# Startup order across the ACT and DVE queues (context preparation, weight split, first-tile work), and the order of the DMAs that fill the stacked value operand

A Trainium2 kernel in raw Bass, reviewed for correctness before it was run.

## The reference

~~~python
import numpy as np
import jax
import jax.numpy as jnp
def _softmax(x, axis=-1):
    return jax.nn.softmax(x, axis=axis)
def _gelu(x):
    return jax.nn.gelu(x, approximate=True)
def _silu(x):
    return jax.nn.silu(x)
def _sigmoid(x):
    return jax.nn.sigmoid(x)
def _layernorm(x, axis=-1, eps=1e-05):
    m = jnp.mean(x, axis=axis, keepdims=True)
    v = jnp.var(x, axis=axis, keepdims=True)
    return (x - m) / jnp.sqrt(v + eps)
def _scatter_add(tgt, idx, src, axis=0):
    return tgt.at[idx].add(src)
def _segment_sum(src, seg, n):
    return jax.ops.segment_sum(src, seg, n)
kernel_name = 'mk_flamingo_gated_d1_seqx_r2_99710b'
def setup_inputs(seed: int=0):
    np.random.seed(seed)
    _w = jnp.asarray
    def _rec_inputs():
        import jax
        import jax.numpy as jnp
        _rk = jax.random.key(seed)
        x = -0.000125 + 0.9999 * jax.random.normal(jax.random.fold_in(_rk, 1), (4, 2048, 512), jnp.float32)
        _lenS = 2048 - jax.random.randint(jax.random.fold_in(_rk, 7), (4,), 0, max(1, 2048 // 4) + 1, jnp.int32)
        _lenS2 = 77 - jax.random.randint(jax.random.fold_in(_rk, 8), (4,), 0, max(1, 77 // 4) + 1, jnp.int32)
        _ctx_1024P = jax.random.normal(jax.random.fold_in(_rk, 11), (4, 16, 512), jnp.float32)
        _ctx_1024c = jax.random.dirichlet(jax.random.fold_in(_rk, 511), 0.3 * jnp.ones((16,), jnp.float32), (4, 77))
        _ctx_1024t = jnp.einsum('bsk,bkd->bsd', _ctx_1024c, _ctx_1024P)
        _ctx_1024t = _ctx_1024t * jax.lax.rsqrt(jnp.mean(jnp.square(_ctx_1024t)) + 1e-12) * 0.953939
        ctx_1024 = 4.13588e-05 + 0.999923 * (_ctx_1024t + 0.3 * jax.random.normal(jax.random.fold_in(_rk, 611), (4, 77, 512), jnp.float32))
        _g = jax.random.normal(jax.random.fold_in(_rk, 9001), (2, 1), jnp.float32)
        _g = jnp.sign(_g) * jnp.maximum(jnp.abs(_g), 1.0) + (_g == 0) * 1.0
        g_xattn = _g[0]
        g_ffn = _g[1]
        return (x, ctx_1024, g_xattn, g_ffn)
    x, ctx_1024, g_xattn, g_ffn = _rec_inputs()
    def _L0_xattn_setup():
        import jax, jax.numpy as jnp
        import numpy as np
        key = jax.random.key(seed)
        k1, k2 = jax.random.split(key)
        hidden_states = jax.random.normal(k1, (8, 2048, 512), dtype=jnp.float32)
        visual_hidden_state = jax.random.normal(k2, (8, 512, 512), dtype=jnp.float32)
        return {'hidden_states': hidden_states, 'visual_hidden_state': visual_hidden_state}
    _L0_xattn_all = _L0_xattn_setup()
    _L0_xattn_in = {k: v for k, v in _L0_xattn_all.items() if k in ()}
    del _L0_xattn_all
    def _L0_ffn_setup():
        import jax, jax.numpy as jnp
        import numpy as np
        ALPHA = 1.0
        key = jax.random.key(seed)
        ks = jax.random.split(key, 7)
        B, S, IN, OUT = (8, 4096, 512, 512)
        RANK, DDIM, UDIM = (4, 100, 50)
        return {'hidden_states': jax.random.normal(ks[0], (B, S, IN), dtype=jnp.float32), 'W': jax.random.normal(ks[1], (OUT, IN), dtype=jnp.float32) * 0.02, 'b': jax.random.normal(ks[2], (OUT,), dtype=jnp.float32) * 0.02, 'lora_down': jax.random.normal(ks[3], (RANK, DDIM), dtype=jnp.float32) * 0.1, 'lora_up': jax.random.normal(ks[4], (UDIM, RANK), dtype=jnp.float32) * 0.1, 'down_aux': jax.random.normal(ks[5], (DDIM, IN), dtype=jnp.float32) * 0.03, 'up_aux': jax.random.normal(ks[6], (OUT, UDIM), dtype=jnp.float32) * 0.03}
    _L0_ffn_all = _L0_ffn_setup()
    _L0_ffn_in = {k: v for k, v in _L0_ffn_all.items() if k in ('W', 'b', 'lora_down', 'lora_up', 'down_aux', 'up_aux')}
    del _L0_ffn_all
    return {'x': x, 'ctx_1024': ctx_1024, 'g_xattn': g_xattn, 'g_ffn': g_ffn, 'L0_ffn_W': _L0_ffn_in['W'], 'L0_ffn_b': _L0_ffn_in['b'], 'L0_ffn_lora_down': _L0_ffn_in['lora_down'], 'L0_ffn_lora_up': _L0_ffn_in['lora_up'], 'L0_ffn_down_aux': _L0_ffn_in['down_aux'], 'L0_ffn_up_aux': _L0_ffn_in['up_aux']}
def reference(x, ctx_1024, g_xattn, g_ffn, L0_ffn_W, L0_ffn_b, L0_ffn_lora_down, L0_ffn_lora_up, L0_ffn_down_aux, L0_ffn_up_aux):
    import jax
    import jax.numpy as jnp
    def _L0_xattn_ref(hidden_states, visual_hidden_state):
        import jax, jax.numpy as jnp
        import numpy as np
        fusion_scores = jnp.einsum('bsd,bvd->bsv', hidden_states, visual_hidden_state)
        fusion_probs = jax.nn.softmax(fusion_scores, axis=-1)
        fusion_output = jnp.einsum('bsv,bvd->bsd', fusion_probs, visual_hidden_state)
        return fusion_output
    def _L0_ffn_ref(hidden_states, W, b, lora_down, lora_up, down_aux, up_aux):
        import jax, jax.numpy as jnp
        import numpy as np
        ALPHA = 1.0
        lilora_weight = up_aux @ (lora_up @ (lora_down @ down_aux))
        base = jnp.einsum('bsi,oi->bso', hidden_states, W) + b
        delta = jnp.einsum('bsi,oi->bso', hidden_states, lilora_weight)
        return base + ALPHA * delta
    x = x + jnp.tanh(g_xattn[0]) * _L0_xattn_ref(_layernorm(x, axis=-1), ctx_1024)
    x = x + jnp.tanh(g_ffn[0]) * _L0_ffn_ref(_layernorm(x, axis=-1), L0_ffn_W, L0_ffn_b, L0_ffn_lora_down, L0_ffn_lora_up, L0_ffn_down_aux, L0_ffn_up_aux)
    return x
_drawn_inputs = setup_inputs
def setup_inputs(seed=0):
    import zlib
    import numpy as np
    out = dict(_drawn_inputs(seed))
    spreads = {}
    factors = {'L0_ffn_b': 4.324,
     'L0_ffn_lora_down': 3.111,
     'L0_ffn_lora_up': 3.38,
     'L0_ffn_down_aux': 3.202,
     'L0_ffn_up_aux': 3.347}
    for name, (base, spread) in spreads.items():
        noise = np.random.default_rng([zlib.crc32(name.encode()), seed]).standard_normal(out[name].shape)
        drawn = base * np.exp(spread * noise) if base else spread * noise
        out[name] = jnp.asarray(drawn.astype(out[name].dtype))
    for name, factor in factors.items():
        out[name] = (out[name] * factor).astype(out[name].dtype)
    return out
~~~

## The kernel before

This version passed the check below.

~~~python
from contextlib import ExitStack
import concourse.bass as bass
from concourse import mybir
F32 = mybir.dt.float32
F32R = mybir.dt.float32r
ALU = mybir.AluOpType
ACT = mybir.ActivationFunctionType
AX = mybir.AxisListType
P = 128
EPS = 1e-5
XRING = 8
UNIT = 2
ORING = 4
def build_kernel(nc, x, ctx_in, W, b_gates, low_in, low_out, out):
    B, S, D = x.shape
    V = ctx_in.shape[1]
    LR = low_in.shape[1] - D
    U = low_out.shape[0]
    LQ = 32
    KC = D // P
    TB = S // P
    T = B * TB
    HB = XRING
    STATS, ROWS, CENTRE, TURN, PRODUCT, TAKE, SWITCH = HB, HB + 1, HB + 2, HB + 3, HB + 4, HB + 5, 2 * HB - 1
    H = D // 2
    VP = V + 1
    CUT = V - 32
    K2 = V + CUT
    assert TB == 2 * HB and 2 * K2 >= 3 * V and K2 <= P and D == 512
    x_units = x.rearrange("b (u p n) d -> (b u) p n d", p=P, n=UNIT)
    out_units = out.rearrange("b (u p n) d -> (b u) p n d", p=P, n=UNIT)
    with ExitStack() as stack:
        def sb(name, shape, dt=F32):
            return stack.enter_context(nc.sbuf_tensor(name, shape, dt))
        def ps(name, shape, dt=F32):
            return stack.enter_context(nc.psum_tensor(name, shape, dt))
        def sem(name):
            return stack.enter_context(nc.semaphore(name))
        ident = sb("ident", [P, P])
        b_row = sb("b_row", [P, D + 2])
        tg = sb("tg", [P, 2])
        half_neg = sb("half_neg", [P, 1])
        eps = sb("eps", [P, 1])
        bias_g = sb("bias_g", [P, D])
        low_in_sb = sb("low_in_sb", [low_in.shape[0], LR + D])
        low_out_sb = sb("low_out_sb", [U, LR + D])
        up_st = sb("up_st", [LR, D], F32R)
        dn_st = sb("dn_st", [LR, D], F32R)
        dn_bn = sb("dn_bn", [LR, 6])
        dn_mv = sb("dn_mv", [LR, 2])
        w_rows = sb("w_rows", [P, KC, D])
        w_cent = sb("w_cent", [P, KC, D])
        w_bn = sb("w_bn", [P, 2, 6])
        w_mv = sb("w_mv", [P, 2, 2])
        w_nmean = sb("w_nmean", [P, 2])
        wc = sb("wc", [P, KC, 2, D + VP], F32R)
        c_rows = sb("c_rows", [V, D])
        c_bn = sb("c_bn", [V, 6])
        c_mv = sb("c_mv", [V, 2])
        c_cent = sb("c_cent", [V, D])
        ct = sb("ct", [P, 2, KC, V], F32R)
        v_hi = sb("v_hi", [V, 2 * D], F32R)
        v_lo = sb("v_lo", [V, 2 * D], F32R)
        stacks = sb("stacks", [K2, 2, 2, 2 * D], F32R)
        x_sb = sb("x_sb", [P, XRING, D])
        xT = sb("xT", [P, 2, 2, KC, P], F32R)
        bn = sb("bn", [P, 2, 6])
        mv = sb("mv", [P, 4, 2])
        var_eps = sb("var_eps", [P, 4])
        rstd = sb("rstd", [P, 4])
        s_max = sb("s_max", [P, 2])
        neg_max = sb("neg_max", [P, 2])
        expd = sb("expd", [P, 2, V])
        e_sum = sb("e_sum", [P, 2])
        e_inv = sb("e_inv", [P, 2])
        p_ext = sb("p_ext", [P, 4 * V])
        pT = sb("pT", [K2, 2, P], F32R)
        x1 = sb("x1", [P, 2, D])
        x1_sum = sb("x1_sum", [P, 2])
        x1_nmean = sb("x1_nmean", [P, 2])
        squares = sb("squares", [P, D])
        x1_var = sb("x1_var", [P, 4])
        var1_eps = sb("var1_eps", [P, 4])
        rstd1 = sb("rstd1", [P, 4])
        y_sb = sb("y_sb", [P, 4, D])
        x1_bias = sb("x1_bias", [P, 4, D])
        o_sb = sb("o_sb", [P, ORING, D])
        y_ps = ps("y_ps", [P, 2, 2, D])
        a_ps = ps("a_ps", [P, D])
        xt_ps = ps("xt_ps", [P, 2, KC, P])
        c_ps = ps("c_ps", [P, D])
        ct_ps = c_ps[:, 0:KC * V].rearrange("p (c v) -> p c v", c=KC)
        def scores(j):
            return y_ps[:, j, 1, H:H + V]
        def p_transposed(j):
            return y_ps[0:K2, j, 0, H:D].rearrange("p (s r) -> p s r", s=2)
        def w_bank(c):
            return y_ps[:, c // 2, c % 2, :]
        ld_x = [sem(f"ld_x{i}") for i in range(XRING // UNIT)]
        st_o = [sem(f"st_o{i}") for i in range(ORING // UNIT)]
        ld_w = [sem(f"ld_w{i}") for i in range(2)]
        ld_b, ld_gates, ld_in, ld_out, ld_ctx = (sem(n) for n in ("ld_b", "ld_gates", "ld_in", "ld_out", "ld_ctx"))
        zeroed, ident_ok, tg_ok, biasg_ok = (sem(n) for n in ("zeroed", "ident_ok", "tg_ok", "biasg_ok"))
        low_mm, dn_own, dn_ok, up_hi_ok, up_ok = (sem(n) for n in ("low_mm", "dn_own", "dn_ok", "up_hi_ok", "up_ok"))
        w_centred = [sem(f"w_centred{i}") for i in range(2)]
        w_own, w_nmean_ok, w_tr, w_hi_ok, w_lo_ok = (sem(n) for n in ("w_own", "w_nmean_ok", "w_tr", "w_hi_ok", "w_lo_ok"))
        c_own, c_centred, c_tr, ct_hi_ok, ct_lo_ok = (sem(n) for n in ("c_own", "c_centred", "c_tr", "ct_hi_ok", "ct_lo_ok"))
        c_cols, cw_mm, v_hi_ok, v_lo_ok = (sem(n) for n in ("c_cols", "cw_mm", "v_hi_ok", "v_lo_ok"))
        stacked = [sem(f"stacked{i}") for i in range(2)]
        xt_ready, xh_ready, xl_ready, x_done = (sem(n) for n in ("xt_ready", "xh_ready", "xl_ready", "x_done"))
        bn_ok, mv_ready, rs_own, rstd_ready = (sem(n) for n in ("bn_ok", "mv_ready", "rs_own", "rstd_ready"))
        max_own, nmax_ready, exp_done, inv_own, hi_own, p_ready = (
            sem(n) for n in ("max_own", "nmax_ready", "exp_done", "inv_own", "hi_own", "p_ready"))
        s_ready, pt_ready, pT_ready, a_ready, y_ready, y_right_ok, y_left_ok = (
            sem(n) for n in ("s_ready", "pt_ready", "pT_ready", "a_ready", "y_ready", "y_right_ok", "y_left_ok"))
        x1_ready, nmean_ready, var1_ready, x1b_ready, rs1_own, rstd1_ready, out_ready = (
            sem(n) for n in ("x1_ready", "nmean_ready", "var1_ready", "x1b_ready", "rs1_own", "rstd1_ready", "out_ready"))
        def all_tiles(eng, step, prep):
            for k in range(0, HB):
                step(k, k)
            with eng.Fori(0, B - 1) as n:
                for k in range(HB, 2 * HB):
                    step(n * TB + k, k)
                    prep(n + 1, k)
                for k in range(2 * HB, 3 * HB):
                    step(n * TB + k, k)
            for k in range(HB, 2 * HB + 1):
                step((B - 1) * TB + k, k)
        def real(t):
            return not isinstance(t, int) or 0 <= t < T
        def first(t, n):
            return isinstance(t, int) and t < n
        def x_landed(eng, t, k):
            eng.wait_ge(ld_x[k % XRING // UNIT], 16 * (unit_turn(t, k, XRING) + 1))
        def unit_turn(t, k, ring):
            return t // ring if isinstance(t, int) else (t - k % ring) // ring
        block = stack.enter_context(nc.Block())
        def load_w(eng, half):
            eng.dma_start(w_rows[:, 2 * half:2 * half + 2, :],
                          W.rearrange("(c p) d -> p c d", p=P)[:, 2 * half:2 * half + 2, :]).then_inc(ld_w[half], 16)
        @block.sync
        def _(sp):
            def ready(v):
                return v if isinstance(v, int) else sp.snap(v)
            def load_x(u, slot):
                sp.dma_start(x_sb[:, UNIT * slot:UNIT * slot + UNIT, :],
                             x_units[bass.ds(u, 1)].rearrange("o p n d -> p (o n) d")).then_inc(ld_x[slot], 16)
            def load_ctx(n):
                sp.dma_start(c_rows[:, :], ctx_in[bass.ds(n, 1)].rearrange("o v d -> (o v) d")).then_inc(ld_ctx, 16)
            def stack_rows(n, part):
                if isinstance(n, int):
                    sp.wait_ge(zeroed, 1)
                else:
                    sp.wait_ge(y_ready, TB * n - (HB if part == 0 else 0))
                sp.wait_ge(v_hi_ok, 2 * n + 2)
                sp.wait_ge(v_lo_ok, 2 * n + 2)
                hi, lo, to = v_hi[:, :].bitcast(F32), v_lo[:, :].bitcast(F32), stacks[:, part, :, :].bitcast(F32)
                for rows, source in ((to[0:V, 0, :], lo), (to[V:K2, 0, :], hi[0:CUT, :]),
                                     (to[0:V - CUT, 1, :], hi[CUT:V, :]), (to[V - CUT:2 * V - CUT, 1, :], hi)):
                    sp.dma_start(rows, source).then_inc(stacked[part], 16)
            def unit(u, k, load):
                o, i = k % (ORING // UNIT), k % (XRING // UNIT)
                u = ready(u)
                u_load = ready(u + XRING // UNIT) if load else None
                sp.wait_ge(out_ready, UNIT * u + UNIT)
                sp.dma_start(out_units[bass.ds(u, 1)].rearrange("o p n d -> p (o n) d"),
                             o_sb[:, UNIT * o:UNIT * o + UNIT, :]).then_inc(st_o[o], 16)
                if load:
                    load_x(u_load, i)
            sp.dma_start(low_in_sb[:, :], low_in).then_inc(ld_in, 16)
            sp.dma_start(low_out_sb[:, :], low_out).then_inc(ld_out, 16)
            load_w(sp, 1)
            load_x(0, 0)
            for u in range(1, XRING // UNIT):
                load_x(u, u)
            for part in range(2):
                stack_rows(0, part)
            NU = TB // UNIT
            with sp.Fori(0, B - 1) as n:
                for k in range(NU):
                    if k == 1:
                        n_load = ready(n + 1)
                        sp.wait_ge(v_lo_ok, 2 * n + 2)
                        load_ctx(n_load)
                    if k >= NU - 2:
                        stack_rows(n + 1, k - (NU - 2))
                    unit(n * NU + k, k, True)
            for k in range(NU):
                unit((B - 1) * NU + k, k, k < NU - XRING // UNIT)
            for s in st_o:
                sp.wait_ge(s, 16 * (T // ORING))
        @block.gpsimd
        def _(pool):
            pool.memset(ident[:, :], 0.0).then_inc(ident_ok, 1)
            pool.memset(half_neg[:, :], -0.5).then_inc(ident_ok, 1)
            pool.memset(eps[:, :], EPS).then_inc(ident_ok, 1)
            pool.wait_ge(ident_ok, 3)
            pool.affine_select(out=ident[:, :], in_=ident[:, :], compare_op=ALU.not_equal, fill=1.0,
                               base=0, pattern=[[-1, P]], channel_multiplier=1).then_inc(ident_ok, 1)
            pool.memset(stacks[:, :, 1, :].bitcast(F32), 0.0).then_inc(zeroed, 1)
            pool.memset(wc[:, :, :, D + V:D + VP].bitcast(F32), 0.0).then_inc(zeroed, 1)
            def step(t, k):
                if real(t - 1):
                    j, q = (k - 1) % 2, (k - 1) % 4
                    if first(t - 1, 1):
                        pool.wait_ge(biasg_ok, 1)
                    pool.wait_ge(x1_ready, t)
                    if not first(t, 5):
                        pool.wait_ge(out_ready, t - 4)
                    pool.tensor_tensor(x1_bias[:, q, :], x1[:, j, :], bias_g[:, :], ALU.add).then_inc(x1b_ready, 1)
                    pool.wait_ge(var1_ready, t)
                    pool.tensor_tensor(var1_eps[:, q:q + 1], x1_var[:, q:q + 1], eps[:, :], ALU.add)\
                        .then_inc(rs1_own, 1)
                    pool.wait_ge(rs1_own, t)
                    pool.tensor_tensor(rstd1[:, q:q + 1], var1_eps[:, q:q + 1], half_neg[:, :], ALU.pow)\
                        .then_inc(rstd1_ready, 1)
                if real(t + 2):
                    q = (k + 2) % 4
                    pool.wait_ge(mv_ready, t + 3)
                    pool.tensor_tensor(var_eps[:, q:q + 1], mv[:, q, 1:2], eps[:, :], ALU.add).then_inc(rs_own, 1)
                    pool.wait_ge(rs_own, t + 3)
                    pool.tensor_tensor(rstd[:, q:q + 1], var_eps[:, q:q + 1], half_neg[:, :], ALU.pow)\
                        .then_inc(rstd_ready, 1)
            def prep(n, k):
                pass
            for k in (-2, -1):
                step(k, k)
            all_tiles(pool, step, prep)
        @block.scalar
        def _(act):
            load_w(act, 0)
            act.dma_start(c_rows[:, :], ctx_in[0]).then_inc(ld_ctx, 16)
            act.dma_start(b_row[:, D:D + 2], b_gates[D:D + 2].partition_broadcast(P)).then_inc(ld_gates, 16)
            act.dma_start(b_row[:, 0:D], b_gates[0:D].partition_broadcast(P)).then_inc(ld_b, 16)
            def prep(n, k):
                if k == STATS:
                    act.wait_ge(ld_ctx, 16 * n + 16)
                    if not isinstance(n, int):
                        for s in stacked:
                            act.wait_ge(s, 64 * n)
                    act.activation(v_hi[:, 0:D], c_rows[:, :], ACT.Copy, scale=tg[0:V, 0:1]).then_inc(v_hi_ok, 1)
                if k == TURN:
                    act.wait_ge(c_tr, n + 1)
                    act.activation(ct[:, 0, :, :], ct_ps, ACT.Copy).then_inc(ct_hi_ok, 1)
                if k == TAKE:
                    act.wait_ge(cw_mm, n + 1)
                    act.activation(v_hi[:, D:2 * D], c_ps[0:V, :], ACT.Copy, scale=tg[0:V, 0:1]).then_inc(v_hi_ok, 1)
            def ctx_columns(n):
                if isinstance(n, int):
                    act.wait_ge(zeroed, 2)
                else:
                    act.wait_ge(s_ready, TB * n)
                act.wait_ge(ct_lo_ok, n + 1)
                for part in range(2):
                    act.activation(wc[:, :, part, D:D + V], ct[:, part, :, :].bitcast(F32), ACT.Copy).then_inc(c_cols, 1)
            def step(t, k):
                if real(t - 1):
                    act.wait_ge(pt_ready, t)
                    if not first(t, 2):
                        act.wait_ge(y_ready, t - 1)
                    act.activation(pT[:, :, :], p_transposed((k - 1) % 2), ACT.Copy).then_inc(pT_ready, 1)
                if real(t + 1):
                    j = (k + 1) % 2
                    act.wait_ge(xt_ready, t + 2)
                    if not first(t, 1):
                        act.wait_ge(x_done, t)
                    act.activation(xT[:, j, 0, :, :], xt_ps[:, j, :, :], ACT.Copy).then_inc(xh_ready, 1)
                if real(t):
                    j = k % 2
                    act.wait_ge(nmax_ready, t + 1)
                    act.activation(expd[:, j, :], scores(j), ACT.Exp, bias=neg_max[:, j:j + 1],
                                   scale=rstd[:, k % 4:k % 4 + 1], accum_out=e_sum[:, j:j + 1]).then_inc(exp_done, 1)
                if real(t - 1):
                    j, q = (k - 1) % 2, (k - 1) % 4
                    act.wait_ge(y_ready, t)
                    if not first(t, 5):
                        act.wait_ge(out_ready, t - 4)
                    act.activation(y_sb[:, q, H:D], y_ps[:, j, 1, 0:H], ACT.Copy).then_inc(y_right_ok, 1)
                    act.activation(y_sb[:, q, 0:H], y_ps[:, j, 0, 0:H], ACT.Copy).then_inc(y_left_ok, 1)
                if k == SWITCH and not isinstance(t, int):
                    ctx_columns((t - k) // TB + 1)
                if real(t - 1):
                    j, q = (k - 1) % 2, (k - 1) % 4
                    act.wait_ge(nmean_ready, t)
                    if not first(t, 2):
                        act.wait_ge(var1_ready, t - 1)
                    act.activation(squares[:, :], x1[:, j, :], ACT.Square, bias=x1_nmean[:, j:j + 1], scale=D ** -0.5,
                                   accum_out=x1_var[:, q:q + 1]).then_inc(var1_ready, 1)
            act.wait_ge(ld_gates, 16)
            act.activation(tg[:, :], b_row[:, D:D + 2], ACT.Tanh).then_inc(tg_ok, 1)
            act.wait_ge(ld_w[1], 16)
            for i in range(2):
                act.activation(w_cent[:, 2 + i, :], w_rows[:, 2 + i, :], ACT.Copy, scale=-1.0 / D,
                               accum_out=w_nmean[:, i:i + 1]).then_inc(w_nmean_ok, 1)
            for i in range(2):
                act.wait_ge(w_nmean_ok, i + 1)
                act.activation(w_cent[:, 2 + i, :], w_rows[:, 2 + i, :], ACT.Identity, bias=w_nmean[:, i:i + 1])\
                    .then_inc(w_centred[1], 1)
            act.wait_ge(low_mm, 2)
            act.activation(up_st[:, :], c_ps[0:LR, :], ACT.Copy).then_inc(up_hi_ok, 1)
            step(-1, -1)
            act.wait_ge(tg_ok, 1)
            prep(0, STATS)
            prep(0, TURN)
            for c in range(KC):
                act.wait_ge(w_tr, c + 1)
                act.activation(wc[:, c, 0, 0:D], w_bank(c), ACT.Copy, scale=tg[:, 1:2]).then_inc(w_hi_ok, 1)
            ctx_columns(0)
            prep(0, TAKE)
            act.wait_ge(ld_b, 16)
            act.activation(bias_g[:, :], b_row[:, 0:D], ACT.Copy, scale=tg[:, 1:2]).then_inc(biasg_ok, 1)
            all_tiles(act, step, prep)
        @block.tensor
        def _(pe):
            pe.wait_ge(ld_in, 16)
            pe.matmul(a_ps[0:LR, :], low_in_sb[:, 0:LR], low_in_sb[:, LR:LR + D], start=True, stop=True)\
                .then_inc(low_mm, 1)
            pe.wait_ge(ld_out, 16)
            pe.matmul(c_ps[0:LR, :], low_out_sb[:, 0:LR], low_out_sb[:, LR:LR + D], start=True, stop=True)\
                .then_inc(low_mm, 1)
            def prep(n, k):
                if k == TURN:
                    pe.wait_ge(c_centred, n + 1)
                    if isinstance(n, int):
                        pe.wait_ge(up_ok, 1)
                    else:
                        pe.wait_ge(v_lo_ok, 2 * n)
                    for c in range(KC):
                        mm = pe.transpose(ct_ps[:, c, :], c_cent[:, c * P:(c + 1) * P], ident[0:V, 0:V])
                    mm.then_inc(c_tr, 1)
                if k == PRODUCT:
                    pe.wait_ge(ct_hi_ok, n + 1)
                    pe.wait_ge(ct_lo_ok, n + 1)
                    m = 0
                    for c in range(KC):
                        for lhs, rhs in ((0, 0), (1, 0), (0, 1)):
                            if isinstance(n, int) and lhs == 0:
                                pe.wait_ge(w_lo_ok if rhs else w_hi_ok, c + 1)
                            mm = pe.matmul(c_ps[0:V, :], ct[:, lhs, c, :], wc[:, c, rhs, 0:D],
                                           start=(m == 0), stop=(m == 3 * KC - 1))
                            m += 1
                    mm.then_inc(cw_mm, 1)
            def x_transposes(t, k):
                x_landed(pe, t, k)
                if not first(t, 2):
                    pe.wait_ge(xl_ready, t - 1)
                for c in range(KC):
                    mm = pe.transpose(xt_ps[:, k % 2, c, :], x_sb[:, k % XRING, c * P:(c + 1) * P], ident[:, :])
                mm.then_inc(xt_ready, 1)
            def x_product(t, k, h, chunks):
                n = H if h == 0 else H + VP
                for c in chunks:
                    for part, w in ((0, 0), (0, 1), (1, 0)):
                        mm = pe.matmul(y_ps[:, k % 2, h, 0:n], xT[:, k % 2, part, c, :], wc[:, c, w, h * H:h * H + n],
                                       start=(c == 0 and part == 0 and w == 0),
                                       stop=(c == KC - 1 and part == 1), skip_group_check=True)
                if c == KC - 1:
                    mm.then_inc(s_ready if h == 1 else x_done, 1)
            def p_transposes(t, k):
                pe.wait_ge(p_ready, t + 1)
                for s in range(2):
                    mm = pe.matmul(p_transposed(k % 2)[:, s, :], p_ext[:, s * K2:(s + 1) * K2], ident[:, :],
                                   is_transpose=True, start=False, stop=True, skip_group_check=True)
                mm.then_inc(pt_ready, 1)
            def p_product(t, k):
                pe.wait_ge(pT_ready, t + 1)
                pair = k % TB // HB
                if k % HB == 0:
                    pe.wait_ge(stacked[pair], 64 * (t // TB + 1) if isinstance(t, int) else 4 * (t - k % TB + TB))
                if not first(t, 1):
                    pe.wait_ge(x1_ready, t)
                for s in range(2):
                    mm = pe.matmul(a_ps[:, :], pT[:, s, :], stacks[:, pair, s, 0:D], start=(s == 0), stop=(s == 1))
                mm.then_inc(a_ready, 1)
                for h in (1, 0):
                    for s in range(2):
                        mm = pe.matmul(y_ps[:, k % 2, h, 0:H], pT[:, s, :], stacks[:, pair, s, D + h * H:D + (h + 1) * H],
                                       start=False, stop=(s == 1), skip_group_check=True)
                mm.then_inc(y_ready, 1)
            def step(t, k):
                if real(t):
                    pe.wait_ge(xl_ready, t + 1)
                    if not first(t, 2):
                        pe.wait_ge(y_right_ok, t - 1)
                    if k % TB == 0:
                        pe.wait_ge(c_cols, 2 * (t // TB) + 2 if isinstance(t, int) else (t + TB) // (TB // 2))
                    x_product(t, k, 1, range(KC - 1))
                if real(t - 1):
                    p_transposes(t - 1, k - 1)
                if real(t + 1):
                    x_transposes(t + 1, k + 1)
                if real(t):
                    x_product(t, k, 1, range(KC - 1, KC))
                if real(t - 1):
                    p_product(t - 1, k - 1)
                if real(t):
                    if not first(t, 2):
                        pe.wait_ge(y_left_ok, t - 1)
                    x_product(t, k, 0, range(KC))
            def w_transposes(half):
                for i in range(2):
                    pe.wait_ge(w_centred[half], i + 1)
                    o = 2 * half + i
                    for c in range(KC):
                        pe.matmul(w_bank(c)[:, o * P:(o + 1) * P], w_cent[:, o, c * P:(c + 1) * P], ident[:, :],
                                  is_transpose=True, start=(o == 0), stop=False, skip_group_check=True)
            pe.wait_ge(ident_ok, 4)
            w_transposes(0)
            step(-1, -1)
            w_transposes(1)
            pe.wait_ge(dn_ok, 1)
            pe.wait_ge(up_ok, 1)
            for c in range(KC):
                pe.matmul(w_bank(c), dn_st[:, c * P:(c + 1) * P], up_st[:, :], start=False, stop=True,
                          skip_group_check=True).then_inc(w_tr, 1)
            prep(0, TURN)
            prep(0, PRODUCT)
            all_tiles(pe, step, prep)
        @block.vector
        def _(dve):
            dve.memset(p_ext[:, :], 0.0).then_inc(hi_own, 1)
            def ctx_rows_lo(n):
                dve.wait_ge(c_own, 2 * n + 1)
                dve.wait_ge(v_hi_ok, 2 * n + 1)
                dve.scalar_tensor_tensor(out=v_lo[:, 0:D], in0=c_rows[:, :], scalar=tg[0:V, 0:1],
                                         in1=v_hi[:, 0:D].bitcast(F32), op0=ALU.mult, op1=ALU.subtract)\
                    .then_inc(v_lo_ok, 1)
            def ctx_mean(n):
                dve.bn_aggr(c_mv[:, :], c_bn[:, :]).then_inc(c_own, 1)
            def prep(n, k):
                if k == STATS:
                    dve.wait_ge(ld_ctx, 16 * n + 16)
                    dve.bn_stats(c_bn[:, :], c_rows[:, :]).then_inc(c_own, 1)
                if k == ROWS:
                    ctx_rows_lo(n)
                    ctx_mean(n)
                if k == CENTRE:
                    dve.wait_ge(c_own, 2 * n + 2)
                    dve.tensor_scalar(c_cent[:, :], c_rows[:, :], c_mv[:, 0:1], None, ALU.subtract)\
                        .then_inc(c_centred, 1)
                if k == TURN:
                    dve.wait_ge(ct_hi_ok, n + 1)
                    dve.tensor_tensor(ct[:, 1, :, :], ct_ps, ct[:, 0, :, :].bitcast(F32), ALU.subtract)\
                        .then_inc(ct_lo_ok, 1)
                if k == TAKE:
                    dve.wait_ge(v_hi_ok, 2 * n + 2)
                    dve.scalar_tensor_tensor(out=v_lo[:, D:2 * D], in0=c_ps[0:V, :], scalar=tg[0:V, 0:1],
                                             in1=v_hi[:, D:2 * D].bitcast(F32), op0=ALU.mult, op1=ALU.subtract)\
                        .then_inc(v_lo_ok, 1)
            p_pair = p_ext[:, :].rearrange("p (a v) -> p a v", a=2)[:, :, 0:V].bitcast(F32R)
            def output(t, k):
                q = k % 4
                dve.wait_ge(y_left_ok, t + 1)
                dve.wait_ge(rstd1_ready, t + 1)
                dve.wait_ge(x1b_ready, t + 1)
                if not first(t, ORING):
                    dve.wait_ge(st_o[q // UNIT], 16 * unit_turn(t, k, ORING))
                dve.scalar_tensor_tensor(out=o_sb[:, q, :], in0=y_sb[:, q, :], scalar=rstd1[:, q:q + 1],
                                         in1=x1_bias[:, q, :], op0=ALU.mult, op1=ALU.add).then_inc(out_ready, 1)
            def step(t, k):
                j, i = k % 2, (k - 1) % 2
                if real(t):
                    dve.wait_ge(s_ready, t + 1)
                    dve.reduce_max(s_max[:, j:j + 1], scores(j), AX.X).then_inc(max_own, 1)
                    dve.wait_ge(max_own, t + 1)
                    dve.wait_ge(rstd_ready, t + 1)
                    dve.tensor_scalar(neg_max[:, j:j + 1], s_max[:, j:j + 1], rstd[:, k % 4:k % 4 + 1], -1.0,
                                      ALU.mult, ALU.mult).then_inc(nmax_ready, 1)
                if real(t + 1):
                    dve.wait_ge(xh_ready, t + 2)
                    dve.tensor_tensor(xT[:, i, 1, :, :], xt_ps[:, i, :, :], xT[:, i, 0, :, :].bitcast(F32),
                                      ALU.subtract).then_inc(xl_ready, 1)
                if real(t):
                    dve.wait_ge(exp_done, t + 1)
                    dve.reciprocal(e_inv[:, j:j + 1], e_sum[:, j:j + 1]).then_inc(inv_own, 1)
                    dve.wait_ge(inv_own, t + 1)
                    if first(t, 1):
                        dve.wait_ge(hi_own, 1)
                    else:
                        dve.wait_ge(pt_ready, t)
                    dve.tensor_scalar(p_pair, expd[:, j:j + 1, :].to_broadcast([P, 2, V]), e_inv[:, j:j + 1], None,
                                      ALU.mult).then_inc(hi_own, 1)
                    dve.wait_ge(hi_own, t + 2)
                    dve.scalar_tensor_tensor(out=p_ext[:, V:2 * V].bitcast(F32R), in0=expd[:, j, :],
                                             scalar=e_inv[:, j:j + 1], in1=p_ext[:, 0:V],
                                             op0=ALU.mult, op1=ALU.subtract).then_inc(p_ready, 1)
                if real(t - 1):
                    dve.wait_ge(a_ready, t)
                    if not first(t, 3):
                        dve.wait_ge(var1_ready, t - 2)
                        dve.wait_ge(x1b_ready, t - 2)
                    dve.scalar_tensor_tensor(out=x1[:, i, :], in0=a_ps[:, :], scalar=1.0,
                                             in1=x_sb[:, (k - 1) % XRING, :], op0=ALU.mult, op1=ALU.add,
                                             accum_out=x1_sum[:, i:i + 1]).then_inc(x1_ready, 1)
                    dve.wait_ge(x1_ready, t)
                    dve.tensor_scalar(x1_nmean[:, i:i + 1], x1_sum[:, i:i + 1], -D ** -1.5, None, ALU.mult)\
                        .then_inc(nmean_ready, 1)
                if real(t + 2):
                    x_landed(dve, t + 2, k + 2)
                    dve.bn_stats(bn[:, j, :], x_sb[:, (k + 2) % XRING, :]).then_inc(bn_ok, 1)
                if real(t + 2):
                    dve.wait_ge(bn_ok, t + 3)
                if real(t - 2):
                    output(t - 2, k - 2)
                if real(t + 2):
                    dve.bn_aggr(mv[:, (k + 2) % 4, :], bn[:, j, :]).then_inc(mv_ready, 1)
            dve.wait_ge(ld_w[0], 16)
            for c in range(2):
                dve.bn_stats(w_bn[:, c, :], w_rows[:, c, :]).then_inc(w_own, 1)
            for c in range(2):
                dve.wait_ge(w_own, c + 1)
                dve.bn_aggr(w_mv[:, c, :], w_bn[:, c, :]).then_inc(w_own, 1)
            for c in range(2):
                dve.wait_ge(w_own, 2 + c + 1)
                dve.tensor_scalar(w_cent[:, c, :], w_rows[:, c, :], w_mv[:, c, 0:1], None, ALU.subtract)\
                    .then_inc(w_centred[0], 1)
            dve.wait_ge(low_mm, 1)
            dve.bn_stats(dn_bn[:, :], a_ps[0:LR, :]).then_inc(dn_own, 1)
            dve.wait_ge(dn_own, 1)
            dve.bn_aggr(dn_mv[:, :], dn_bn[:, :]).then_inc(dn_own, 1)
            dve.wait_ge(dn_own, 2)
            dve.tensor_scalar(dn_st[:, :], a_ps[0:LR, :], dn_mv[:, 0:1], None, ALU.subtract).then_inc(dn_own, 1)
            dve.wait_ge(dn_own, 3)
            dve.scalar_tensor_tensor(out=dn_st[2 * LQ:LR, :], in0=a_ps[2 * LQ:LR, :], scalar=dn_mv[2 * LQ:LR, 0:1],
                                     in1=dn_st[2 * LQ:LR, :].bitcast(F32), op0=ALU.subtract, op1=ALU.subtract)\
                .then_inc(dn_ok, 1)
            dve.wait_ge(up_hi_ok, 1)
            dve.tensor_tensor(up_st[LQ:2 * LQ, :], c_ps[LQ:2 * LQ, :], up_st[LQ:2 * LQ, :].bitcast(F32),
                              ALU.subtract).then_inc(up_ok, 1)
            prep(0, STATS)
            dve.wait_ge(c_own, 1)
            ctx_mean(0)
            prep(0, CENTRE)
            step(-2, -2)
            step(-1, -1)
            prep(0, TURN)
            dve.wait_ge(tg_ok, 1)
            for c in range(KC):
                dve.wait_ge(w_hi_ok, c + 1)
                dve.scalar_tensor_tensor(out=wc[:, c, 1, 0:D], in0=w_bank(c), scalar=tg[:, 1:2],
                                         in1=wc[:, c, 0, 0:D].bitcast(F32), op0=ALU.mult, op1=ALU.subtract)\
                    .then_inc(w_lo_ok, 1)
            ctx_rows_lo(0)
            prep(0, TAKE)
            all_tiles(dve, step, prep)
            output(T - 1, TB - 1)
def kernel(x, ctx_1024, g_xattn, g_ffn, L0_ffn_W, L0_ffn_b, L0_ffn_lora_down, L0_ffn_lora_up,
           L0_ffn_down_aux, L0_ffn_up_aux):
    import numpy as np
    import concourse.bacc as bacc
    from concourse.bass_utils import run_bass_kernel_spmd
    nc = bacc.Bacc("TRN2", target_bir_lowering=False, num_devices=1)
    def thrice(a):
        wide = np.zeros((a.shape[0], 64 + a.shape[1]), a.dtype)
        for q in range(3):
            wide[:, 32 * q:32 * q + a.shape[1]] = a
        return wide
    ins = {
        "x": x, "ctx": ctx_1024, "w": L0_ffn_W,
        "b_gates": np.concatenate([L0_ffn_b, g_xattn, g_ffn]),
        "low_in": np.concatenate([thrice(np.transpose(L0_ffn_lora_down)), L0_ffn_down_aux], axis=1),
        "low_out": np.concatenate([thrice(L0_ffn_lora_up), np.transpose(L0_ffn_up_aux)], axis=1),
    }
    arrays, args = {}, []
    for name, a in ins.items():
        arrays[f"in_{name}"] = np.ascontiguousarray(a)
        args.append(nc.dram_tensor(f"in_{name}", arrays[f"in_{name}"].shape, mybir.dt.from_np(arrays[f"in_{name}"].dtype),
                                   kind="ExternalInput").ap())
    out = nc.dram_tensor("out", x.shape, F32, kind="ExternalOutput").ap()
    build_kernel(nc, *args, out)
    r = run_bass_kernel_spmd(nc, [arrays], core_ids=[0])
    return r.results[0]["out"]
~~~

## The change

The change shortens the path from the weight transposes to the first tile. The first tiles' statistics and low half move behind the weight split. The context transpose is taken right after the first weight bank, and the `up_st` copy moves earlier and the first context-rows copy later in the ACT queue. In each `stack_rows` call the sync queue now starts the three copies of `v_hi` after the wait for both high halves, and the wait for the low halves stands only before the `v_lo` copy. Three small DVE helpers let the prologue reuse the loop's pieces without calling whole negative steps.

~~~diff
--- before.py
+++ after.py
@@ -152,13 +152,14 @@
                     sp.wait_ge(zeroed, 1)
                 else:
                     sp.wait_ge(y_ready, TB * n - (HB if part == 0 else 0))
                 sp.wait_ge(v_hi_ok, 2 * n + 2)
+                hi, lo, to = v_hi[:, :].bitcast(F32), v_lo[:, :].bitcast(F32), stacks[:, part, :, :].bitcast(F32)
+                for rows, source in ((to[V:K2, 0, :], hi[0:CUT, :]), (to[0:V - CUT, 1, :], hi[CUT:V, :]),
+                                     (to[V - CUT:2 * V - CUT, 1, :], hi)):
+                    sp.dma_start(rows, source).then_inc(stacked[part], 16)
                 sp.wait_ge(v_lo_ok, 2 * n + 2)
-                hi, lo, to = v_hi[:, :].bitcast(F32), v_lo[:, :].bitcast(F32), stacks[:, part, :, :].bitcast(F32)
-                for rows, source in ((to[0:V, 0, :], lo), (to[V:K2, 0, :], hi[0:CUT, :]),
-                                     (to[0:V - CUT, 1, :], hi[CUT:V, :]), (to[V - CUT:2 * V - CUT, 1, :], hi)):
-                    sp.dma_start(rows, source).then_inc(stacked[part], 16)
+                sp.dma_start(to[0:V, 0, :], lo).then_inc(stacked[part], 16)
             def unit(u, k, load):
                 o, i = k % (ORING // UNIT), k % (XRING // UNIT)
                 u = ready(u)
                 u_load = ready(u + XRING // UNIT) if load else None
@@ -291,22 +292,23 @@
             act.wait_ge(ld_w[1], 16)
             for i in range(2):
                 act.activation(w_cent[:, 2 + i, :], w_rows[:, 2 + i, :], ACT.Copy, scale=-1.0 / D,
                                accum_out=w_nmean[:, i:i + 1]).then_inc(w_nmean_ok, 1)
+            act.wait_ge(low_mm, 2)
+            act.activation(up_st[:, :], c_ps[0:LR, :], ACT.Copy).then_inc(up_hi_ok, 1)
             for i in range(2):
                 act.wait_ge(w_nmean_ok, i + 1)
                 act.activation(w_cent[:, 2 + i, :], w_rows[:, 2 + i, :], ACT.Identity, bias=w_nmean[:, i:i + 1])\
                     .then_inc(w_centred[1], 1)
-            act.wait_ge(low_mm, 2)
-            act.activation(up_st[:, :], c_ps[0:LR, :], ACT.Copy).then_inc(up_hi_ok, 1)
             step(-1, -1)
             act.wait_ge(tg_ok, 1)
-            prep(0, STATS)
-            prep(0, TURN)
             for c in range(KC):
                 act.wait_ge(w_tr, c + 1)
                 act.activation(wc[:, c, 0, 0:D], w_bank(c), ACT.Copy, scale=tg[:, 1:2]).then_inc(w_hi_ok, 1)
+                if c == 0:
+                    prep(0, TURN)
             ctx_columns(0)
+            prep(0, STATS)
             prep(0, TAKE)
             act.wait_ge(ld_b, 16)
             act.activation(bias_g[:, :], b_row[:, 0:D], ACT.Copy, scale=tg[:, 1:2]).then_inc(biasg_ok, 1)
             all_tiles(act, step, prep)
@@ -447,8 +449,17 @@
                     dve.scalar_tensor_tensor(out=v_lo[:, D:2 * D], in0=c_ps[0:V, :], scalar=tg[0:V, 0:1],
                                              in1=v_hi[:, D:2 * D].bitcast(F32), op0=ALU.mult, op1=ALU.subtract)\
                         .then_inc(v_lo_ok, 1)
             p_pair = p_ext[:, :].rearrange("p (a v) -> p a v", a=2)[:, :, 0:V].bitcast(F32R)
+            def x_transposed_lo(t, k):
+                dve.wait_ge(xh_ready, t + 1)
+                dve.tensor_tensor(xT[:, k % 2, 1, :, :], xt_ps[:, k % 2, :, :], xT[:, k % 2, 0, :, :].bitcast(F32),
+                                  ALU.subtract).then_inc(xl_ready, 1)
+            def row_stats(t, k):
+                x_landed(dve, t, k)
+                dve.bn_stats(bn[:, k % 2, :], x_sb[:, k % XRING, :]).then_inc(bn_ok, 1)
+            def row_mean_var(t, k):
+                dve.bn_aggr(mv[:, k % 4, :], bn[:, k % 2, :]).then_inc(mv_ready, 1)
             def output(t, k):
                 q = k % 4
                 dve.wait_ge(y_left_ok, t + 1)
                 dve.wait_ge(rstd1_ready, t + 1)
@@ -466,11 +477,9 @@
                     dve.wait_ge(rstd_ready, t + 1)
                     dve.tensor_scalar(neg_max[:, j:j + 1], s_max[:, j:j + 1], rstd[:, k % 4:k % 4 + 1], -1.0,
                                       ALU.mult, ALU.mult).then_inc(nmax_ready, 1)
                 if real(t + 1):
-                    dve.wait_ge(xh_ready, t + 2)
-                    dve.tensor_tensor(xT[:, i, 1, :, :], xt_ps[:, i, :, :], xT[:, i, 0, :, :].bitcast(F32),
-                                      ALU.subtract).then_inc(xl_ready, 1)
+                    x_transposed_lo(t + 1, k + 1)
                 if real(t):
                     dve.wait_ge(exp_done, t + 1)
                     dve.reciprocal(e_inv[:, j:j + 1], e_sum[:, j:j + 1]).then_inc(inv_own, 1)
                     dve.wait_ge(inv_own, t + 1)
@@ -495,16 +504,15 @@
                     dve.wait_ge(x1_ready, t)
                     dve.tensor_scalar(x1_nmean[:, i:i + 1], x1_sum[:, i:i + 1], -D ** -1.5, None, ALU.mult)\
                         .then_inc(nmean_ready, 1)
                 if real(t + 2):
-                    x_landed(dve, t + 2, k + 2)
-                    dve.bn_stats(bn[:, j, :], x_sb[:, (k + 2) % XRING, :]).then_inc(bn_ok, 1)
+                    row_stats(t + 2, k + 2)
                 if real(t + 2):
                     dve.wait_ge(bn_ok, t + 3)
                 if real(t - 2):
                     output(t - 2, k - 2)
                 if real(t + 2):
-                    dve.bn_aggr(mv[:, (k + 2) % 4, :], bn[:, j, :]).then_inc(mv_ready, 1)
+                    row_mean_var(t + 2, k + 2)
             dve.wait_ge(ld_w[0], 16)
             for c in range(2):
                 dve.bn_stats(w_bn[:, c, :], w_rows[:, c, :]).then_inc(w_own, 1)
             for c in range(2):
@@ -530,17 +538,22 @@
             prep(0, STATS)
             dve.wait_ge(c_own, 1)
             ctx_mean(0)
             prep(0, CENTRE)
-            step(-2, -2)
-            step(-1, -1)
-            prep(0, TURN)
             dve.wait_ge(tg_ok, 1)
             for c in range(KC):
                 dve.wait_ge(w_hi_ok, c + 1)
                 dve.scalar_tensor_tensor(out=wc[:, c, 1, 0:D], in0=w_bank(c), scalar=tg[:, 1:2],
                                          in1=wc[:, c, 0, 0:D].bitcast(F32), op0=ALU.mult, op1=ALU.subtract)\
                     .then_inc(w_lo_ok, 1)
+                if c == 0:
+                    prep(0, TURN)
+            x_transposed_lo(0, 0)
+            for t in range(2):
+                row_stats(t, t)
+            dve.wait_ge(bn_ok, 2)
+            for t in range(2):
+                row_mean_var(t, t)
             ctx_rows_lo(0)
             prep(0, TAKE)
             all_tiles(dve, step, prep)
             output(T - 1, TB - 1)
~~~

## The check

The check is the build for the chip, then a run in the instruction-level simulator with its race detector on. The run must end, and the outputs must be finite and agree with the reference within bounds. The ways it can end:

A. it passes
B. a data race: two accesses to the same memory (SBUF, PSUM or DRAM) that nothing orders, a PSUM bank conflict among them
C. a semaphore race: a wait that different increments can meet, or an increment or clear that is not ordered with a wait and can change what the wait sees
D. deadlock or hang: instructions wait on each other for ever, whether the build finds the cycle, the simulator stops, or the run times out
E. NaN or inf turns up in an output or on the way
F. wrong values: finite, but they differ from the reference by more than the check allows
G. a read of memory that was never written or still holds another tile's data, or an access out of bounds
H. the build refuses the kernel: no space, an operand or instruction that the hardware rules do not allow, or a check of the builder such as low-precision accumulation
I. the chip stops the program with an error

## The review, before the run

**DVE/ACT/PE/SP prologue cycle, the riskiest part.**
- ACT now runs `up_st`, the two centring activations, `step(-1,-1)`, then the weight loop with `prep(0, TURN)` after c=0.
- The TURN wait `c_tr >= 1` needs PE to finish all four `w_tr` matmuls and then see `c_centred >= 1`. Those matmuls wait for `dn_ok` and `up_ok`, behind PE's earlier waits for `ident_ok`, both `w_centred` semaphores and the first x load. DVE gives `dn_ok`, `up_ok` and `c_centred` before its own weight loop.
- `up_hi_ok` needs `low_mm >= 2`, PE's first two matmuls, which wait only on loads.
- DVE's TURN after c=0 waits for `ct_hi_ok >= 1`. ACT gives it after its own c=0 and does not need `w_lo_ok`.
- `ctx_columns(0)` needs `ct_lo_ok >= 1`, which DVE gives after c=0.
- `ctx_rows_lo(0)` needs `v_hi_ok >= 1`, from ACT's STATS after `ctx_columns(0)`.
- ACT's TAKE needs `cw_mm`. PE's PRODUCT needs `w_hi_ok` and `w_lo_ok` up to 4, both complete without TAKE. No cycle exists.

**PSUM banks.**
- The `c_ps` chain is low matmul, ACT `up_st`, DVE (`up_ok`), PE transposes, ACT (`ct_hi_ok`), DVE (`ct_lo_ok`), PE product, ACT TAKE, DVE TAKE. Each arrow still has its wait. Batch 1's transposes wait `v_lo_ok >= 2`.
- While one engine is in `c_ps`, the others are in other banks. ACT on `w_bank(c+1)` and DVE on `w_bank(c)` use different banks.
- PE's first write into `y_ps` as a product follows `w_lo_ok >= 4`, so the weight reads are over.
- DVE now reads `xt_ps[:, 0]` later. PE writes that bank again only at tile 2, behind `xl_ready >= 1`. Tile 1 uses the other bank.

**DVE helpers against the old steps.**
- `x_transposed_lo(t + 1, k + 1)` waits `xh_ready >= t + 2`. Its buffer (k+1)%2 equals the old i = (k-1)%2.
- `row_stats(t + 2, k + 2)` uses bn[(k+2)%2], equal to the old j.
- The prologue gives `xl_ready` = 1, `bn_ok` = 2 and `mv_ready` = 2, exactly the totals of the old two negative steps. Step 0 then waits `bn_ok >= 3` after its own increment.
- Both statistics precede the aggregates, but they use `bn[:, 0]` and `bn[:, 1]`, and `dve.wait_ge(bn_ok, 2)` covers both.
- Step 0's rewrite of `bn[:, 0]` follows `rstd_ready >= 1`, which Pool gives only after `mv_ready >= 1`.
- Pool's two early steps wait `mv_ready` 1 and 2, both met. x loads are awaited by `x_landed`, with target 16.

**v_hi, v_lo and c_rows.**
- ACT alone increments `v_hi_ok`, STATS then TAKE, so value 1 still means the left half and 2 means both.
- `ctx_rows_lo(0)` reads columns 0:D while ACT may write D:2D, which is disjoint.
- The next context load waits `v_lo_ok >= 2n + 2`, which follows ACT's later read of `c_rows` through `v_hi_ok`.

**Stack DMAs, every trip.**
- Three high copies plus one low copy give 4 × 16 = 64 per part and batch, as before. PE waits 64(n+1) and ACT waits 64n, so no partial count is ever awaited.
- With V=77, CUT=45 and K2=122, destinations are slot 0 rows 0:77 and 77:122, and slot 1 rows 0:32 and 32:109. None overlap. Rows 109:122 stay zero from the memset awaited by `zeroed`.
- High copies follow `v_hi_ok >= 2n + 2`, which covers both halves. The low copy follows `v_lo_ok >= 2n + 2`.
- The overwrite guard on `y_ready` (16n-8 or 16n) still stands before all four.
- ACT rewrites `v_hi` only after both `stacked` counts, and DVE's rewrite of `v_lo` waits on that ACT write.

**Others.** No operand shape, dtype or arithmetic changes. `tg` is guarded by `tg_ok` on both engines. `wc` padding reaches PE through `zeroed >= 2` and `c_cols >= 2`.

Least trust goes to the interleaved `prep(0, TURN)` in the two weight loops, where a missed dependency would hang. The chain above closes it.

A 93%, B 2%, C 1%, D 2%, E 0.3%, F 0.7%, G 0.5%, H 0.4%, I 0.1%.

Forecast: A.

## The result

The version passed the check.

## An earlier try

An earlier version of this change deadlocked:

~~~text
DeadlockException: Deadlock detected!
simulate(): machine quiescent with 39 timeline(s) still parked — deadlock:
  core 0 I-1370: parked on DeviceAcquire { device: Engine { engine: PE, component: WAIT_STAGE }, role: OTHER, parts: DeviceParts { mask: 65535, mode: 0 } }
  core 0 I-1370: parked on SemWait { wait: SyncWait { sync_type: semaphore, id: 142, ant_name: Some("xl_ready"), wait_mode: sem_ge_imm, wait_value: Some(2), wait_reg: None }, receive_overhead_ns: 29 }
  core 0 I-1371: parked on DeviceAcquire { device: Engine { engine: PE, component: WAIT_STAGE }, role: OTHER, parts: DeviceParts { mask: 65535, mode: 0 } }
  core 0 I-1372: parked on DeviceAcquire { device: Engine { engine: PE, component: WAIT_STAGE }, role: OTHER, parts: DeviceParts { mask: 65535, mode: 0 } }
  core 0 I-1373: parked on DeviceAcquire { device: Engine { engine: PE, component: WAIT_STAGE }, role: OTHER, parts: DeviceParts { mask: 65535, mode: 0 } }
  core 0 I-1374: parked on DeviceAcquire { device: Engine { engine: PE, component: WAIT_STAGE }, role: OTHER, parts: DeviceParts { mask: 65535, mode: 0 } }
[cut]
~~~

From that version to this one:

~~~diff
--- before.py
+++ after.py
@@ -450,6 +450,15 @@
                                              in1=v_hi[:, D:2 * D].bitcast(F32), op0=ALU.mult, op1=ALU.subtract)\
                         .then_inc(v_lo_ok, 1)
             p_pair = p_ext[:, :].rearrange("p (a v) -> p a v", a=2)[:, :, 0:V].bitcast(F32R)
+            def x_transposed_lo(t, k):
+                dve.wait_ge(xh_ready, t + 1)
+                dve.tensor_tensor(xT[:, k % 2, 1, :, :], xt_ps[:, k % 2, :, :], xT[:, k % 2, 0, :, :].bitcast(F32),
+                                  ALU.subtract).then_inc(xl_ready, 1)
+            def row_stats(t, k):
+                x_landed(dve, t, k)
+                dve.bn_stats(bn[:, k % 2, :], x_sb[:, k % XRING, :]).then_inc(bn_ok, 1)
+            def row_mean_var(t, k):
+                dve.bn_aggr(mv[:, k % 4, :], bn[:, k % 2, :]).then_inc(mv_ready, 1)
             def output(t, k):
                 q = k % 4
                 dve.wait_ge(y_left_ok, t + 1)
@@ -469,9 +478,7 @@
                     dve.tensor_scalar(neg_max[:, j:j + 1], s_max[:, j:j + 1], rstd[:, k % 4:k % 4 + 1], -1.0,
                                       ALU.mult, ALU.mult).then_inc(nmax_ready, 1)
                 if real(t + 1):
-                    dve.wait_ge(xh_ready, t + 2)
-                    dve.tensor_tensor(xT[:, i, 1, :, :], xt_ps[:, i, :, :], xT[:, i, 0, :, :].bitcast(F32),
-                                      ALU.subtract).then_inc(xl_ready, 1)
+                    x_transposed_lo(t + 1, k + 1)
                 if real(t):
                     dve.wait_ge(exp_done, t + 1)
                     dve.reciprocal(e_inv[:, j:j + 1], e_sum[:, j:j + 1]).then_inc(inv_own, 1)
@@ -498,14 +505,13 @@
                     dve.tensor_scalar(x1_nmean[:, i:i + 1], x1_sum[:, i:i + 1], -D ** -1.5, None, ALU.mult)\
                         .then_inc(nmean_ready, 1)
                 if real(t + 2):
-                    x_landed(dve, t + 2, k + 2)
-                    dve.bn_stats(bn[:, j, :], x_sb[:, (k + 2) % XRING, :]).then_inc(bn_ok, 1)
+                    row_stats(t + 2, k + 2)
                 if real(t + 2):
                     dve.wait_ge(bn_ok, t + 3)
                 if real(t - 2):
                     output(t - 2, k - 2)
                 if real(t + 2):
-                    dve.bn_aggr(mv[:, (k + 2) % 4, :], bn[:, j, :]).then_inc(mv_ready, 1)
+                    row_mean_var(t + 2, k + 2)
             dve.wait_ge(ld_w[0], 16)
             for c in range(2):
                 dve.bn_stats(w_bn[:, c, :], w_rows[:, c, :]).then_inc(w_own, 1)
@@ -541,8 +547,12 @@
                     .then_inc(w_lo_ok, 1)
                 if c == 0:
                     prep(0, TURN)
-            step(-1, -1)
-            step(-2, -2)
+            x_transposed_lo(0, 0)
+            for t in range(2):
+                row_stats(t, t)
+            dve.wait_ge(bn_ok, 2)
+            for t in range(2):
+                row_mean_var(t, t)
             ctx_rows_lo(0)
             prep(0, TAKE)
             all_tiles(dve, step, prep)
~~~

## Which parts matter

Each of these was run through the same check:

- the change without its part at lines 156 to 160 (from `sp.wait_ge(v_lo_ok, 2 * n + 2)`) of the kernel before: passed the check
- the change without its part at lines 295 to 304 (from `for i in range(2):`) of the kernel before: failed with a data race ("RaceCondition: Single-core race (core 0) / WRITE(ct) without proper synchronization with prior op WRITE(ct) which is Activation instruction #13, but this WRITE is only synchronized with Activation instructions through #10. / Prior Instruction I-702 : ACT Activation wait:S[c_tr]>=1 out=[dt.float32r@ct_set:[[616, 128], [1, 308]]] in=[dt.float32@c_ps_set:[[512, 128], [1, 308]], 0, 1, 0] func=ActivationFunctionType.Copy  update:S[ct_hi_ok]++1")

## Why

The check passed. The places with least slack hold as follows.

**The DVE prologue.** The new order issues `row_stats(0, 0)` and `row_stats(1, 1)`, then `dve.wait_ge(bn_ok, 2)`, then both aggregates. Two increments stand before the wait that needs two.

The earlier try had `step(-1, -1)` before `step(-2, -2)`. In `step(-1)`, one `bn_stats` raised `bn_ok` to 1 and `dve.wait_ge(bn_ok, t + 3)` then asked for 2. The missing increment sat in `step(-2)`, later in the same queue, so DVE waited on work it had not reached.

PE's parked line fits. Step 1's `pe.wait_ge(xl_ready, t + 1)` asks for 2. `xl_ready` stood at 1, from the `real(t + 1)` part of `step(-1)`. The second increment belongs to DVE's step 0, which comes after the stuck wait. DVE's own line is not in the cut output, but the diff between the two versions changes only this order and the helpers, and the new order passes.

**`prep(0, TURN)` in both weight loops.**
- ACT's TURN waits for `c_tr`. PE raises it after all four `w_tr` matmuls, and neither those nor PE's transposes wait for anything ACT does after its c=0 copy.
- DVE's TURN waits for `ct_hi_ok`, raised by ACT's TURN. ACT's `ctx_columns(0)` waits for `ct_lo_ok`, raised by DVE's TURN.
- Putting ACT's TURN after `ctx_columns(0)` would close a cycle through DVE (not run).

**The run without lines 295 to 304.** The old `prep(0, STATS)` and `prep(0, TURN)` come back while the new calls further down stay, so TURN runs twice. Both write the high half of `ct`: 308 elements of a 616-element row, as in I-702, and only ACT's TURN writes that half.

Counting ACT's four DMA issues and then each activation, Tanh is 5, the two means 6 and 7, the two centrings 8 and 9, `up_st` (back in its old place) 10, the first `xT` copy 11, STATS 12 and the first TURN 13. The second TURN waits only on PE. PE's work is ordered after ACT through `w_centred[1]`, which ends at 9, and through `up_ok`, which follows `up_st` at 10. So nothing orders the second write after the first. This count is a reading that fits the message; the tool does not print it.

That run shows that the removed and added calls must go together. It does not show that moving `up_st` is needed.

**`v_hi_ok`.** STATS still precedes TAKE in ACT's queue, so 1 means the left half and 2 both halves. Swapping them would let `ctx_rows_lo(0)` pass its wait before the left half is written (not run).

**The stack DMAs.** Three high copies and one low copy add 4 × 16 = 64 per part and batch, and PE waits for `64 * (t // TB + 1)`. ACT waits for `64 * n` on both semaphores before it rewrites `v_hi`, and the next batch's DMAs wait for that rewrite. Increments of two batches therefore cannot mix in one wait. The change without this part also passed, so either order passes the check.

**The PSUM accumulator `c_ps`.** `up_ok`, `c_tr`, `ct_hi_ok`, `ct_lo_ok`, `cw_mm` and TAKE still pass it from engine to engine. PE's product cannot overwrite the transposes, because it waits for `ct_lo_ok`.

The evidence does not settle whether any part saves time, and the DVE prologue alone was not left out in any run.

## On a chip

No run on a chip is shown, so real queue timing and the numbers from the float32r splits and the activation tables stay open. The Trainium skill's page "VectorE: DVE Perf Modes" says program order alone does not make a read after a write safe on that engine; the code meets this for the moved statistics with `dve.wait_ge(bn_ok, 2)`.

## The review in hindsight

The forecast was right, and the deciding step was the count of the DVE prologue: "`xl_ready` = 1, `bn_ok` = 2 and `mv_ready` = 2", with the remark that `dve.wait_ge(bn_ok, 2)` stands after both statistics. The earlier try failed on exactly that order.

The second deciding step was tracing TURN through PE, ACT and DVE in code order, including that ACT's TURN does not need `w_lo_ok`. The review gave the interleaved TURN the least trust and expected a slip there to hang. The run with part of that edit left out failed there too, but with a write-after-write race on `ct`, because TURN ran twice. The review did not say that each prologue call must run exactly once per engine, though its count of `v_hi_ok` relied on it for STATS.

One small imprecision: it has ACT on `w_bank(c+1)` while DVE is on `w_bank(c)`. Nothing in ACT's weight loop, TURN included, waits for DVE's weight loop, so ACT can be more than one bank ahead. The conclusion stands, since the banks still differ.

## What to carry to other kernels

When prologue steps are reordered within one engine, count each semaphore at every wait that this engine both raises and awaits; a total reached only by later work in the same queue is a deadlock, as `bn_ok` was in the earlier try. When a call is moved, check that it runs exactly once: a second write by ACT or DVE to the same buffer needs its own ordering even on one engine, as the race on `ct` shows. When several DMAs share a semaphore, check that every wait asks for the full sum and that the next round cannot start early.
